# A change to a kernel

A Trainium2 kernel in raw Bass. Each change is traced through the code before it is run; then its result is given, and at the end why.

## The inputs

The reference program's inputs, by name, type and shape:

~~~text
L0_attn_x: float32 [8, 512, 128]
L0_attn_w_qkv: float32 [128, 384]
L0_attn_w_out: float32 [128, 128]
L0_attn_b_out: float32 [128]
L0_attn_mask_logits: float32 [5]
L0_ffn_Wr: float32 [8, 128]
L0_ffn_br: float32 [8]
L0_ffn_W1: float32 [8, 512, 128]
L0_ffn_b1: float32 [8, 512]
L0_ffn_W2: float32 [8, 128, 512]
L0_ffn_b2: float32 [8, 128]
L0_ffn_gamma: float32 [128]
L0_ffn_beta: float32 [128]
~~~

## The kernel

This version passes the check below. Parts that the changes do not touch are left out, as marked.

~~~python
from contextlib import ExitStack
import numpy as np
import concourse.bass as bass
from concourse import mybir
from concourse.alu_op_type import AluOpType as ALU
ACT = mybir.ActivationFunctionType
F32 = mybir.dt.float32
F32R = mybir.dt.float32r
BF16 = mybir.dt.bfloat16
I32 = mybir.dt.int32
U32 = mybir.dt.uint32
X = mybir.AxisListType.X
NB = 8
SCALE = 1.0 / np.sqrt(8.0)
# ... lines 15 to 20 left out
T_PV = LAG + 3
T_OE = T_PV + 7
# ... lines 23 to 30 stand in the diff
REGION = [512 * (hi - lo) for lo, hi in GROUPS]
# ... lines 32 to 48 stand in the diff
    def wait_ge(self, sem, n):
        if n > self.passed.get(id(sem), 0):
            self.engine.wait_ge(sem, n)
            self.passed[id(sem)] = n
def batch_at(G, offset):
    b, rest = divmod(G - offset, HS)
    return b if rest == 0 and 0 <= b < NB else None
# ... lines 56 to 58 left out
def tile_at(G, offset):
    i, rest = divmod(G - T_B - offset, 4)
    return i if rest == 0 and 0 <= i < ALL_TILES else None
# ... lines 62 to 65 left out
def ring_order():
    uses = []
    for G in TICKS:
# ... lines 69 to 71 left out
        for name, at in (("q", T_Q), ("k", T_K), ("v", T_V)):
# ... lines 73 to 76 left out
        for half in range(2):
            if batch_at(G, T_OUT + half) is not None:
                uses.append(("out", 2 * batch_at(G, T_OUT + half) + half))
        if batch_at(G, T_RANK) is not None:
            uses.append(("rank", batch_at(G, T_RANK)))
        if tile_at(G, T_XT) is not None:
            uses.append(("x", tile_at(G, T_XT)))
        if tile_at(G, T_ZT) is not None:
            uses.append(("z", tile_at(G, T_ZT)))
    return uses
def final_at(G, stage):
    return [b for b in range(NB) if G == C_AT[b] + C_APART[b // 6][stage]]
# ... lines 89 to 95 stand in the diff
        def psum(name, shape):
            return ctx.enter_context(nc.psum_tensor(name, shape, F32))
        def sem(name):
            return ctx.enter_context(nc.semaphore(name))
        def sems(name, n):
            return [sem(f"{name}{i}") for i in range(n)]
        def dram(name, shape, dt=F32):
            return nc.dram_tensor(name, shape, dt, kind="Internal").ap()
        pe, act, dve, pool, sp = nc.tensor, nc.scalar, nc.vector, nc.gpsimd, nc.sync
        d_first, d_v, d_out_w, d_rest, d_id = (sem(f"d_{n}") for n in ("first", "v", "out_w", "rest", "id"))
        d_raw, d_ws = sems("d_raw", 2), sem("d_ws")
        d_x = sems("d_x", 4)
        d_qw, d_q0, d_q1, d_ow, d_ol, d_dl, d_rw, d_rl = (
# ... lines 109 to 115 stand in the diff
        p_qk, p_v, p_mx, p_out, p_rank, p_x, p_z = (
            sem(f"p_{n}") for n in ("qk", "v", "mx", "out", "rank", "x", "z"))
# ... lines 118 to 133 stand in the diff
        ident = sb("ident", [128, 128])
        CW = sb("CW", [128, 136])
# ... lines 136 to 140 left out
        ga, be = sb("ga", [128, 128]), sb("be", [128, 128])
        brs = sb("brs", [128, 8])
# ... lines 143 to 152 stand in the diff
        W = [sb(f"W{i}", [128, 2048], F32R) for i in range(WB)]
        BT = [sb(f"BT{i}", [128, 5]) for i in range(WB)]
# ... lines 155 to 162 left out
        identR = sb("identR", [128, 128], F32R)
        Oe = sb("Oe", [128, 2, 512])
# ... lines 165 to 171 stand in the diff
        top = sb("top", [128, 4, 8])
        idx = sb("idx", [128, 4, 8], U32)
        idf = sb("idf", [128, 4, 2])
        gap = sb("gap", [128, 3, 4])
        oh = sb("oh", [128, 2, 4, 8])
# ... lines 177 to 193 stand in the diff
        xl = [qk0[:, 1024 + 512 * i:1024 + 512 * i + 512] for i in range(2)]
        hH = [qk0[:, 2048 + 512 * i:2048 + 512 * i + 512] for i in range(4)]
# ... lines 196 to 202 stand in the diff
        wqk_t, cm = Oc[:, 0:256], Oc[:, 256:384]
        qk_dram = [dram(f"qk_dram{i}", (4, 2, 3, 8, 2048)) for i in range(2)]
# ... lines 205 to 214 stand in the diff
        def over(ap):
            return ap.unsqueeze(2).to_broadcast([128, 4, 8])
        def over_t(ap, n, t=4):
            return ap.unsqueeze(1).to_broadcast([128, t, n])
        freed_by = {"t": s_exp, "q": s_qlo, "k": s_qlo, "v": s_vs, "mx": s_qt, "out": s_r, "rank": s_base,
# ... lines 220 to 226 stand in the diff
        def h_bank(n):
            return (psS[0][:, 0, :], psS[0][:, 1, :], psS[1][:, 0, :])[n % 3]
        def y_bank(i):
            return (psS[1][:, 1, :], psO[:])[i % 2]
        def sync_program():
            o = Once(sp)
            sp.dma_start(bs[:, 0:640], basis).then_inc(d_first, 16)
# ... lines 234 to 236 left out
            sp.dma_start(ident[:], ident_c).then_inc(d_id, 16)
            sp.dma_start(wvs[:], wv).then_inc(d_v, 16)
            sp.dma_start(CW[:, 0:128], center).then_inc(d_out_w, 16)
# ... lines 240 to 242 left out
            for e in range(2):
                sp.dma_start(rw[:, e, 0:512], w1T[:, 512 * e:512 * e + 512]).then_inc(d_raw[e], 16)
# ... lines 245 to 258 stand in the diff
                    if b >= 4:
                        o.wait_ge(s_xtb, b - 3)
                    sp.dma_start(xTs[b % 4][:], xT[:, 512 * b:512 * b + 512]).then_inc(d_x[b % 4], 16)
                for w, at in ((0, T_Q), (1, T_K)):
                    b = batch_at(G, at)
# ... lines 264 to 289 left out
                if (G - 14) % 16 == 0 and 0 <= e < 8:
                    o.wait_ge(s_wlo, 2 * e + 2)
                    sp.dma_start(ws[e], W[e % WB][:].bitcast(F32)).then_inc(d_ws, 16)
                    if e < 6:
                        sp.dma_start(rw[:, e % 2, 0:512], w1T[:, 512 * e + 1024:512 * e + 1536]
                                     ).then_inc(d_raw[e % 2], 16)
                        sp.dma_start(rw[:, e % 2, 512:1024], w2T[:, 512 * e + 1024:512 * e + 1536]
# ... lines 297 to 314 stand in the diff
                    b, g = divmod(n, 4)
                    o.wait_ge(s_oe, n + 1)
# ... lines 317 to 320 left out
                b = batch_at(G, T_OL)
# ... lines 322 to 335 left out
                if b is not None:
                    o.wait_ge(d_rw[b % 2], 16 * (b // 2 + 1))
                    o.wait_ge(s_tri, 1)
                    sp.dma_start(Dr[:], r_dram[b % 2].unsqueeze(1).to_broadcast([16, 8, 512])).then_inc(d_rl[b % 2], 16)
                i = tile_at(G, T_LOAD)
                if i is not None:
                    k = 0 if i < TILES[0] else 1
                    n = i - k * TILES[0]
                    if n == 0:
                        o.wait_ge(s_tab, 2 * (k + 1))
                        lo, hi = GROUPS[k]
                        for c in range(2):
                            o.wait_ge(d_send[c], 64 * hi)
                        o.wait_ge(d_fill, 16 * (2 + hi))
# ... lines 350 to 360 stand in the diff
                        o.wait_ge(s_ye, i - WB + 1)
                    sp.dma_start(W[i % WB][:].bitcast(F32),
# ... lines 363 to 375 stand in the diff
            for i in range(4):
                o.wait_ge(d_fin[i], 16 * NB // 4)
# ... lines 378 to 519 left out
        def scalar_program():
# ... lines 521 to 526 left out
            for G in TICKS:
# ... lines 528 to 547 left out
                if G == T_K + 1:
# ... lines 549 to 553 left out
                    act.copy(woX[:], psS[1][:, 0, 0:136]).then_inc(s_set, 1)
                n = group_at(G, T_OE)
                if n is not None:
# ... lines 557 to 559 left out
                    act.copy(Oe[:, n % 2, :], psO[:]).then_inc(s_oe, 1)
                b = batch_at(G, T_V)
                if b is not None:
                    o.wait_ge(p_v, b + 1)
                    o.wait_ge(s_ones, 4)
                    if b >= 2:
                        o.wait_ge(s_pv, 16 * (b - 1))
                    act.copy(V[b % 2][:, :, :, 0:8], bank("v", b)[:].rearrange("p (t h d) -> p t h d", t=4, h=16)
                             ).then_inc(s_vs, 1)
                for half in range(2):
                    b = batch_at(G, T_OUT + half)
# ... lines 571 to 577 stand in the diff
                                 ).then_inc(s_r, 1)
                b = batch_at(G, T_GAP)
                if b is not None:
                    o.wait_ge(s_gap, b + 1)
                    act.activation(gap[:, 1, :], gap[:, 0, :], ACT.Exp).then_inc(s_gexp, 1)
                i = tile_at(G, T_XT)
                if i is not None:
                    o.wait_ge(p_x, i + 1)
                    if i < 2:
                        o.wait_ge(s_t, 2 * STEPS)
                    else:
                        o.wait_ge(s_h, 4 * (i - 1))
                    act.copy(xh[i % 2], bank("x", i)[:]).then_inc(s_xh, 1)
                i = tile_at(G, T_YE)
                if i is not None:
                    o.wait_ge(s_y, 4 * i + 4)
                    if i < 2:
# ... lines 595 to 600 stand in the diff
                    i, c = divmod(n, 4)
                    o.wait_ge(s_h, n + 1)
# ... lines 603 to 606 left out
                    act.activation(hF[n % 3], h_bank(n), ACT.Relu, bias=BT[i % WB][:, c:c + 1]).then_inc(s_relu, 1)
                i = tile_at(G, T_ZT)
# ... lines 609 to 629 stand in the diff
            dve.memset(QK[0][:, 0, :].bitcast(F32), 0.0).then_inc(s_clear[0], 1)
            dve.memset(QK[0][:, 1, :].bitcast(F32), 1.0).then_inc(s_clear[0], 1)
            dve.memset(epsb[:], EPS).then_inc(s_eps, 1)
            o.wait_ge(s_sig, 1)
            dve.tensor_scalar(ml[:, 0:5], ml[:, 0:5], 1.0, None, ALU.add).then_inc(s_sig, 1)
            o.wait_ge(s_sig, 2)
            dve.reciprocal(ml[:, 0:5], ml[:, 0:5]).then_inc(s_sig, 1)
            o.wait_ge(s_sig, 3)
            o.wait_ge(d_first, 48)
            dve.tensor_scalar(cm, bs[:, 0:128], ml[:, 0:1], None, ALU.mult).then_inc(s_cm, 1)
            for f in range(1, 5):
                o.wait_ge(s_cm, f)
                dve.scalar_tensor_tensor(out=cm, in0=bs[:, 128 * f:128 * f + 128], scalar=ml[:, f:f + 1], in1=cm,
                                         op0=ALU.mult, op1=ALU.add).then_inc(s_cm, 1)
            for G in TICKS:
# ... lines 645 to 660 left out
                if b is not None:
# ... lines 662 to 664 left out
                    dve.reciprocal(Rc[:], Dc[:]).then_inc(s_rec, 1)
                b = batch_at(G, T_LN)
                if b is not None:
                    o.wait_ge(s_r, 2 * b + 2)
                    for t in range(4):
                        dve.bn_stats(stat[:, t, :], R[b % 2][:, t, 0:128]).then_inc(s_bn, 1)
                    o.wait_ge(s_bn, 4 * b + 4)
                    if b:
                        o.wait_ge(s_rs, 15 * b)
                    for t in range(4):
                        dve.bn_aggr(mvs[:, t, :], stat[:, t, :]).then_inc(s_mv, 1)
                    o.wait_ge(s_mv, 4 * b + 4)
                    dve.tensor_scalar(ve[:], mvs[:, :, 1], EPS, None, ALU.add).then_inc(s_rs, 1)
# ... lines 678 to 684 stand in the diff
                    dve.tensor_scalar(rs[:].bitcast(I32), rs[:].bitcast(I32), -1, MAGIC, ALU.mult, ALU.add
                                      ).then_inc(s_rs, 1)
                b = batch_at(G, T_ROUTE)
                if b is not None:
                    o.wait_ge(s_lg, 2 * b + 2)
                    for t in range(4):
                        dve.max(top[:, t, :], lg[:, t, :]).then_inc(s_top, 1)
                    o.wait_ge(s_top, 4 * b + 4)
                    if b:
                        o.wait_ge(s_gexp, b)
                    dve.tensor_tensor(gap[:, 0, :], top[:, :, 1], top[:, :, 0], ALU.subtract).then_inc(s_gap, 1)
                    for t in range(4):
                        dve.max_index(idx[:, t, :], top[:, t, :], lg[:, t, :]).then_inc(s_idx, 1)
                    o.wait_ge(s_idx, 4 * b + 4)
                    dve.tensor_copy(idf[:], idx[:, :, 0:2]).then_inc(s_idf, 1)
                    o.wait_ge(s_idf, b + 1)
                    if b:
                        o.wait_ge(s_one, 2 * b)
                    for c in range(2):
                        dve.tensor_tensor(oh[:, c], over(idf[:, :, c]), over_t(iota8, 8), ALU.is_equal).then_inc(s_oh, 1)
# ... lines 705 to 718 stand in the diff
                    o.wait_ge(p_rank, b + 1)
                    o.wait_ge(s_base, b + 1)
                    dve.tensor_tensor(pos[:], bank("rank", b)[:, 0:32].rearrange("p (t e) -> p t e", t=4),
                                      over_t(base[:, k, :], 8), ALU.add).then_inc(s_pos, 1)
                    o.wait_ge(s_pos, 5 * b + 1)
                    dve.tensor_tensor(base[:, k, :], bank("rank", b)[:, 32:40], base[:, k, :], ALU.add).then_inc(s_base, 1)
                    dve.tensor_tensor(sel[:], oh[:], pos[:].unsqueeze(1).to_broadcast([128, 2, 4, 8]), ALU.mult
                                      ).then_inc(s_pos, 1)
# ... lines 727 to 735 stand in the diff
                i = tile_at(G, T_XT)
# ... lines 737 to 748 stand in the diff
                    if n >= 4:
                        o.wait_ge(s_y, n - 3)
                    dve.tensor_copy(hH[n % 4], hF[n % 3]).then_inc(s_hh, 1)
# ... lines 752 to 784 stand in the diff
            lo, hi = GROUPS[k]
            before = (0, 11)[k]
# ... lines 787 to 789 left out
            o.wait_ge(s_base, 2 + hi - 1)
            dve.tensor_tensor(cnt, base[:, k, :], base0[:, k, :], ALU.subtract).then_inc(s_tcount, 1)
            done(1)
            dve.tensor_tensor(tcmp[:, 0:8, 0:most], cnt.unsqueeze(2).to_broadcast([128, 8, most]),
                              thr[:, 0:most].unsqueeze(1).to_broadcast([128, 8, most]), ALU.is_gt).then_inc(s_tcount, 1)
            done(2)
            dve.tensor_reduce(nt_e[:], tcmp[:, 0:8, 0:most], X, ALU.add).then_inc(s_tcount, 1)
            done(3)
            dve.tensor_tensor(tcmp[:, 0:8, :], lower.rearrange("p (a b) -> p a b", a=8), over_t(nt_e[:], 8, 8),
                              ALU.mult).then_inc(s_tcount, 1)
            done(4)
            dve.tensor_reduce(end_e[:], tcmp[:, 0:8, :], X, ALU.add).then_inc(s_tcount, 1)
# ... lines 802 to 812 left out
            dve.tensor_scalar(tab[k][:, 0, 0:nt_k], tsum[:, 0, 0:nt_k], 7.0, None, ALU.min).then_inc(s_tab, 1)
            dve.tensor_tensor(tsum[:, 1, 0:nt_k], iota[:, 0:nt_k], tsum[:, 1, 0:nt_k], ALU.subtract).then_inc(s_tcount, 1)
            dve.tensor_scalar(tsum[:, 0, 0:nt_k], tsum[:, 0, 0:nt_k], float(region), None, ALU.mult).then_inc(s_tcount, 1)
            done(11)
            dve.scalar_tensor_tensor(out=tab[k][:, 1, 0:nt_k], in0=tsum[:, 1, 0:nt_k], scalar=512.0,
                                     in1=tsum[:, 0, 0:nt_k], op0=ALU.mult, op1=ALU.add).then_inc(s_tab, 1)
        s_tcount = sem("s_tcount")
        def gpsimd_program():
            o = Once(pool)
            newton_done = 0
            for i in range(2):
                pool.memset(M[i][:].bitcast(F32), 0.0).then_inc(s_ones, 1)
            for i in range(2):
                pool.memset(QK[1][:, i, :].bitcast(F32), float(i)).then_inc(s_clear[1], 1)
            for i in range(2):
                pool.memset(V[i][:], 1.0).then_inc(s_ones, 1)
# ... lines 829 to 835 stand in the diff
                    m = M[n % 2][:].rearrange("q t (j r) -> q t j r", j=4)
                    neg = mx[n % 3][:].rearrange("q (t j) -> q t j", t=4)
# ... lines 838 to 840 left out
                    pool.tensor_copy(m[:, :, :, 24], neg).then_inc(s_mhi, 1)
# ... lines 842 to 848 stand in the diff
                if (G - 3) % 8 == 0 and 0 <= e < 8:
                    o.wait_ge(d_raw[e % 2], 32 * (e // 2 + 1))
                    if e >= WB:
                        o.wait_ge(d_ws, 16 * (e - WB + 1))
                    raw, hi = rw[:, e % 2, 512 * k:512 * k + 512], W[e % WB][:, 1024 * k:1024 * k + 512]
                    pool.tensor_copy(hi, raw).then_inc(s_whi, 1)
                    o.wait_ge(s_whi, 2 * e + k + 1)
                    pool.tensor_tensor(W[e % WB][:, 1024 * k + 512:1024 * k + 1024], raw, hi, ALU.subtract
                                       ).then_inc(s_wlo, 1)
                b = batch_at(G, T_XB)
                if b is not None:
# ... lines 860 to 863 left out
                    pool.tensor_scalar(xTb[:], xTs[b % 4][:], bo[:, 0:1], None, ALU.add).then_inc(s_xtb, 1)
# ... lines 865 to 873 left out
                if b is not None:
# ... lines 875 to 880 left out
                    o.wait_ge(s_rs, newton_done + 2)
                    pool.tensor_scalar(nt[:], nt[:], -0.5, 1.5, ALU.mult, ALU.add).then_inc(s_rs, 1)
                    o.wait_ge(s_rs, newton_done + 3)
                    pool.tensor_tensor(rs[:], rs[:], nt[:], ALU.mult).then_inc(s_rs, 1)
                    newton_done += 4
                b = batch_at(G, T_X1)
                if b is not None:
                    o.wait_ge(s_rs, 15 * b + 15)
                    if b:
                        o.wait_ge(s_idx, 4 * b)
                    pool.tensor_tensor(lg[:], R[b % 2][:, :, 128:136], over(rs[:]), ALU.mult).then_inc(s_lg, 1)
                    o.wait_ge(s_lg, 2 * b + 1)
                    pool.tensor_tensor(lg[:], lg[:], over_t(brs[:], 8), ALU.add).then_inc(s_lg, 1)
                    pool.tensor_tensor(X1[:, b], R[b % 2][:, :, 0:128],
                                       rs[:].unsqueeze(2).to_broadcast([128, 4, 128]), ALU.mult).then_inc(s_x1, 1)
                b = batch_at(G, T_ONE)
                if b is not None:
# ... lines 898 to 945 stand in the diff
        vector_program()
        gpsimd_program()
def _constants():
    n = np.arange(8)
    k = (n[:, None] - n[None, :]) % 8
    basis = np.zeros((128, 5, 128), np.float32)
    for f in range(5):
        c = np.cos(2 * np.pi * f * k / 8) / 8 * (1 if f in (0, 4) else 2)
        for g in range(4):
            for j in range(4):
                h = 4 * g + j
                for a in range(8):
# ... lines 958 to 976 stand in the diff
    a = {k: np.asarray(v) for k, v in inputs.items()}
# ... lines 978 to 981 left out
    arrays = {
        "x": x,
        "xT": x.reshape(4096, 128).T,
        "wqkvT": np.concatenate([wqkv[:, 0:128].T, wqkv[:, 128:256].T], axis=1),
        "wv": wqkv[:, 256:384],
        "w_outT": a["L0_attn_w_out"].T,
        "b_out": a["L0_attn_b_out"].reshape(128, 1),
# ... lines 989 to 991 left out
        "w1T": W1.reshape(4096, 128).T,
        "w2T": W2.transpose(0, 2, 1).reshape(32, 128, 128).transpose(1, 0, 2).reshape(128, 4096),
        "biasT": np.concatenate([b1.reshape(8, 4, 128).transpose(0, 2, 1), a["L0_ffn_b2"][:, :, None]], axis=2),
# ... lines 995 to 1000 stand in the diff
    args = [nc.dram_tensor(n, v.shape, mybir.dt.from_np(v.dtype), kind="ExternalInput").ap() for n, v in arrays.items()]
# ... lines 1002 to 1005 left out
~~~

## The check

Each version is built for the chip and then run in the instruction-level simulator with its race detector on. The run must end, and the outputs must be finite and agree with the reference within bounds. A version can fail by a data race, a semaphore race, a deadlock, NaN or inf, wrong values, a read of memory that it has not written, or a refusal by the build. The simulator fills memory that was never written with NaN and refuses most reads of bytes that still belong to an earlier tile. The race detector takes semaphore waits and drains, with what follows from them, as order. Queue order serves between TensorE's matmuls and transposes, except in the row-tile case below; on another engine it does not order a compute instruction's write after an earlier compute instruction's read, whatever the distance. It also counts as data races, when nothing orders them, two engines on one PSUM bank and 32-partition quadrant, reads included; two matmuls from different row tiles of one tiling mode into one bank and quadrant; and two Pool instructions in which different Q7 cores both read or both write the same 16 partitions, the cores being counted from each operand's start partition. A wait on an engine's compute instruction covers its earlier compute instructions. Most reads of SBUF or PSUM bytes last written under another tensor's name are refused, padding included.

## Change 1, to the kernel above

~~~diff
--- before.py
+++ after.py
@@ -23,8 +23,8 @@
 T_OL, T_REC, T_RB, T_XB = T_OE + 28, T_OE + 32, T_OE + 35, 60
 T_NORM, T_OUT, T_LN = 67, 69, 73
 T_NEWT, T_X1, T_ROUTE, T_GAP, T_W, T_ONE = 75, 79, 82, 83, 85, 85
-T_STAGE, T_RANK, T_SEND = 86, 88, 91
-T_TABLE = T_SEND + 7
+T_RANK, T_SEND = 88, 91
+T_TABLE, T_BETA = T_SEND + 7, T_SEND + 9
 GROUPS = ((0, 6), (6, 8))
 TILES = [(2 * 512 * (hi - lo) + 8 * 511) // 512 for lo, hi in GROUPS]
 SPARE = [n - 2 * (hi - lo) for n, (lo, hi) in zip(TILES, GROUPS)]
@@ -32,17 +32,15 @@
 ALL_TILES = sum(TILES)
 UNITS = 4 * ALL_TILES
 GROUP_OF = [0] * 6 + [1] * 2
-ROW = 132
 T_B = STEPS + T_PV - 1
 D_Y = 3
 T_XT, T_LOAD, T_YE, T_ZT = -3, -8, 4 + D_Y, 5 + D_Y
-C_AT = [T_B + 4 * (TILES[0] - 1) + T_ZT + 5 + 5 * k for k in range(6)] + [
-    T_B + 4 * (ALL_TILES - 1) + T_ZT + 4 + 3 * k for k in range(2)]
-C_STAGES = ("load", "sum", "beta", "sd0", "rs0", "norm0", "gamma", "bn1", "sd1", "rs1", "norm1", "store")
-C_APART = [dict(zip(C_STAGES, at)) for at in ((0, 4, 5, 6, 8, 10, 12, 15, 17, 19, 21, 23),
-                                              (0, 2, 2, 3, 3, 4, 5, 6, 7, 7, 8, 10))]
-G_END = C_AT[7] + 14
-XB, WB, ZB, AB = 6, 4, 3, 6
+C_AT = [T_B + 4 * (TILES[0] - 1) + T_ZT + 4 + 7 * k for k in range(6)] + [
+    T_B + 4 * (ALL_TILES - 1) + T_ZT + 2 + 3 * k for k in range(2)]
+C_STAGES = ("load", "sum", "sd0", "cent", "res", "sd1", "rs1", "norm1", "store")
+C_APART = [dict(zip(C_STAGES, at)) for at in ((0, 7, 8, 9, 11, 13, 14, 16, 18), (0, 1, 1, 2, 3, 3, 4, 4, 5))]
+G_END = C_AT[7] + 6
+XB, WB, ZB = 4, 4, 3
 class Once:
     def __init__(self, engine):
         self.engine, self.passed = engine, {}
@@ -89,7 +87,7 @@
 USES = ring_order()
 PLACE = {use: n for n, use in enumerate(USES)}
 def build_program(nc, x, xT, wqkvT, wv, w_outT, b_out, mlog, wrT, br, w1T, w2T, biasT, gamma, beta,
-                  basis, center, ident_c, tri_c, ids_c, base_c, trash_c, spare_c, table_c, out):
+                  basis, center, ident_c, tri_c, base_c, table_c, betaT, out):
     with ExitStack() as ctx:
         def sb(name, shape, dt=F32):
             return ctx.enter_context(nc.sbuf_tensor(name, shape, dt))
@@ -109,7 +107,7 @@
             sems(f"d_{n}", 2) for n in ("qw", "q0", "q1", "ow", "ol", "dl", "rw", "rl"))
         d_fill, d_send = sem("d_fill"), sems("d_send", 2)
         d_w, d_xb, d_yd = sems("d_w", WB), sems("d_xb", XB), sems("d_yd", ZB)
-        d_yc, d_fin = sems("d_yc", 3), sems("d_fin", 4)
+        d_yc, d_fin = sems("d_yc", 12), sems("d_fin", 4)
         s_ones, s_eps, s_idr, s_tri, s_zero, s_sig, s_cm, s_fold, s_set, s_whi, s_wlo = (
             sem(f"s_{n}") for n in ("ones", "eps", "idr", "tri", "zero", "sig", "cm", "fold", "set", "whi", "wlo"))
         s_clear = sems("s_clear", 2)
@@ -118,16 +116,16 @@
         s_s, s_max, s_t, s_exp, s_pv, s_oe = (sem(f"s_{n}") for n in ("s", "max", "t", "exp", "pv", "oe"))
         s_qhi, s_qlo, s_vs, s_qt, s_mhi, s_mlo, s_rec, s_xtb, s_on, s_r = (
             sem(f"s_{n}") for n in ("qhi", "qlo", "vs", "qt", "mhi", "mlo", "rec", "xtb", "on", "r"))
-        s_bn, s_mv, s_rs, s_x1, s_stg, s_lg, s_top, s_idx, s_idf, s_one, s_gap, s_gexp, s_den, s_wa = (
-            sem(f"s_{n}") for n in ("bn", "mv", "rs", "x1", "stg", "lg", "top", "idx", "idf", "one", "gap",
+        s_bn, s_mv, s_rs, s_x1, s_lg, s_top, s_idx, s_idf, s_one, s_gap, s_gexp, s_den, s_wa = (
+            sem(f"s_{n}") for n in ("bn", "mv", "rs", "x1", "lg", "top", "idx", "idf", "one", "gap",
                                     "gexp", "den", "wa"))
-        s_oh, s_ids, s_pos, s_base, s_tab = sem("s_oh"), sem("s_ids"), sem("s_pos"), sem("s_base"), sem("s_tab")
-        s_xh, s_xl, s_at, s_h, s_relu, s_hh, s_y, s_ye, s_z = (
-            sem(f"s_{n}") for n in ("xh", "xl", "at", "h", "relu", "hh", "y", "ye", "z"))
+        s_oh, s_pos, s_base, s_tab, s_nil = sem("s_oh"), sem("s_pos"), sem("s_base"), sem("s_tab"), sem("s_nil")
+        s_xh, s_xl, s_b2, s_h, s_relu, s_hh, s_y, s_ye, s_z = (
+            sem(f"s_{n}") for n in ("xh", "xl", "b2", "h", "relu", "hh", "y", "ye", "z"))
         s_hl = sem("s_hl")
-        s_f, s_nrm, s_x1b, s_gam, s_f2, s_fin = (
-            sem(f"s_{n}") for n in ("f", "nrm", "x1b", "gam", "f2", "fin"))
-        s_cbn, s_cmv, s_sd, s_crs, s_nm = (sems(f"s_{n}", 2) for n in ("cbn", "cmv", "sd", "crs", "nm"))
+        s_f, s_x1b, s_c0, s_cent, s_f2, s_nm, s_fin = (
+            sem(f"s_{n}") for n in ("f", "x1b", "c0", "cent", "f2", "nm", "fin"))
+        s_cbn, s_cmv, s_sd, s_crs = (sems(f"s_{n}", 2) for n in ("cbn", "cmv", "sd", "crs"))
         psS = [psum(f"psS{i}", [128, 2, 512]) for i in range(2)]
         psT = [psum(f"psT{i}", [128, 512]) for i in range(3)]
         psO = psum("psO", [128, 512])
@@ -143,10 +141,10 @@
         ml = sb("ml", [128, 8])
         epsb = sb("epsb", [128, 1])
         tri, ones = sb("tri", [128, 128], BF16), sb("ones", [128, 128], BF16)
-        IDS = sb("IDS", [128, 8, 2, 4], I32)
+        bT = sb("bT", [128, 1])
         base0, base = sb("base0", [128, 2, 8]), sb("base", [128, 2, 8])
         TC = sb("TC", [128, 8 + 64 + 19 + 8])
-        fill = sb("fill", [128, 4, ROW])
+        fill = sb("fill", [128, 512])
         QK = [sb(f"QK{i}", [128, 2, 2048], F32R) for i in range(2)]
         P = sb("P", [128, 12, 512])
         X1 = sb("X1", [128, 8, 4, 128])
@@ -165,7 +163,7 @@
         Oc, Dr, On = (sb(n, [128, 512]) for n in ("Oc", "Dr", "On"))
         Dc, Rc = sb("Dc", [128, 64]), sb("Rc", [128, 64])
         R = [sb(f"R{i}", [128, 4, 136]) for i in range(2)]
-        STG = [sb(f"STG{i}", [128, 2, 4, ROW]) for i in range(2)]
+        wt, posi = sb("wt", [128, 8, 2, 4]), sb("posi", [128, 8, 2, 4], I32)
         stat, mvs = sb("stat", [128, 4, 6]), sb("mvs", [128, 4, 2])
         ve, rs, nt = (sb(n, [128, 4]) for n in ("ve", "rs", "nt"))
         lg = sb("lg", [128, 4, 8])
@@ -177,17 +175,15 @@
         m01 = [sb(f"m01{i}", [128, 40], BF16) for i in range(2)]
         pos, sel = sb("pos", [128, 4, 8]), sb("sel", [128, 2, 4, 8])
         posf = sb("posf", [128, 8])
-        posi = [sb(f"posi{i}", [128, 2, 4], I32) for i in range(2)]
         nt_e, end_e = sb("nt_e", [128, 8]), sb("end_e", [128, 8])
         tcmp, tsum = sb("tcmp", [128, 19, 8]), sb("tsum", [128, 4, 19])
         tab = [sb(f"tab{i}", [128, 2, 19], I32) for i in range(2)]
-        XT = [sb(f"XT{i}", [128, 4, ROW]) for i in range(XB)]
-        spare = sb("spare", [128, 4], I32)
-        at_row = [sb(f"at_row{i}", [128, 4], I32) for i in range(AB)]
+        XT = [sb(f"XT{i}", [128, 4, 128]) for i in range(XB)]
         zt = [sb(f"zt{i}", [128, 4, 128]) for i in range(ZB)]
         cst = [sb(f"cst{i}", [128, 4, 6]) for i in range(2)]
         cmv = [sb(f"cmv{i}", [128, 4, 2]) for i in range(2)]
-        csd, crs, cnm = ([sb(f"{n}{i}", [128, 4]) for i in range(2)] for n in ("csd", "crs", "cnm"))
+        csd, crs = ([sb(f"{n}{i}", [128, 4]) for i in range(2)] for n in ("csd", "crs"))
+        cnm = sb("cnm", [128, 4])
         qk0 = QK[0][:].rearrange("p a b -> p (a b)")
         qk1 = QK[1][:].rearrange("p a b -> p (a b)")
         xh = [qk0[:, 512 * i:512 * i + 512] for i in range(2)]
@@ -196,7 +192,7 @@
         hL = [qk1[:, 512 * i:512 * i + 512] for i in range(4)]
         hF = [rw[:].rearrange("p a b -> p (a b)")[:, 512 * i:512 * i + 512] for i in range(3)]
         pf = P[:].rearrange("p a b -> p (a b)")
-        yc = [pf[:, 1024 * i:1024 * i + 1024].rearrange("p (t c d) -> p t c d", t=4, c=2) for i in range(3)]
+        yc = [pf[:, 1024 * i:1024 * i + 1024].rearrange("p (c t d) -> p c t d", c=2, t=4) for i in range(3)]
         F = [pf[:, 3072 + 512 * i:3072 + 512 * i + 512].rearrange("p (t d) -> p t d", t=4) for i in range(4)]
         yT = [pf[:, 5120 + 512 * i:5120 + 512 * i + 512] for i in range(2)]
         bs = Oe[:].rearrange("p a b -> p (a b)")
@@ -205,10 +201,8 @@
         o_dram = [dram(f"o_dram{i}", (4, 128, 512)) for i in range(2)]
         r_dram = [dram(f"r_dram{i}", (16, 512)) for i in range(2)]
         ws = dram("ws", (8, 128, 2048))
-        xs = [dram(f"xs{i}", (8 * REGION[i] + 512 * SPARE[i], ROW)) for i in range(2)]
-        yd = dram("yd", (2 * 4096 + 512 * ALL_TILES, 128))
+        xs, yd = ([dram(f"{n}{i}", (8 * REGION[i] + 512 * SPARE[i], 128)) for i in range(2)] for n in ("xs", "yd"))
         out_v = out.rearrange("b (t p) d -> b p t d", p=128)
-        yd_v = yd[0:8192, :].rearrange("(b t p c) d -> b p t c d", t=4, p=128, c=2)
         thr, lower, iota, iota8 = TC[:, 0:8], TC[:, 8:72], TC[:, 72:91], TC[:, 91:99]
         def rows(ap_row, n=128):
             return ap_row.partition_broadcast(n)
@@ -220,7 +214,7 @@
                     "x": s_xl, "z": s_z}
         def freed(use):
             name, n = use
-            count = {"q": 2 * n + 1, "k": 2 * n + 2, "rank": n + 2, "z": 4 * n + 4}.get(name, n + 1)
+            count = {"q": 2 * n + 1, "k": 2 * n + 2, "rank": n + 2}.get(name, n + 1)
             return freed_by[name], count
         def bank(name, n):
             return psT[PLACE[name, n] % 3]
@@ -245,14 +239,12 @@
                 sp.dma_start(rw[:, e, 512:1024], w2T[:, 512 * e:512 * e + 512]).then_inc(d_raw[e], 16)
             sp.dma_start(Dr[:, 0:128], tri_c).then_inc(d_rest, 16)
             sp.dma_start(brs[:], rows(br)).then_inc(d_rest, 16)
-            sp.dma_start(IDS[:].rearrange("p b c t -> p (b c t)"), ids_c).then_inc(d_rest, 16)
+            sp.dma_start(bT[:], betaT).then_inc(d_rest, 16)
             sp.dma_start(base0[:].rearrange("p g e -> p (g e)"), rows(base_c)).then_inc(d_rest, 16)
             sp.dma_start(TC[:], rows(table_c)).then_inc(d_rest, 16)
-            sp.dma_start(fill[:].rearrange("p a b -> p (a b)"), trash_c).then_inc(d_rest, 16)
-            sp.dma_start(spare[:], spare_c).then_inc(d_rest, 16)
             sp.dma_start(ga[:], rows(gamma)).then_inc(d_rest, 16)
             sp.dma_start(be[:], rows(beta)).then_inc(d_rest, 16)
-            row = expert = None
+            row, expert = [None] * ALL_TILES, None
             for G in TICKS:
                 b = batch_at(G, T_XIN)
                 if b:
@@ -297,18 +289,17 @@
                                      ).then_inc(d_raw[e % 2], 16)
                 if G in (44, 76):
                     i = G // 76
-                    o.wait_ge(d_rest, 144)
+                    o.wait_ge(s_nil, 1)
                     sp.dma_start(xs[i][8 * REGION[i]:, :].rearrange("(s p r) c -> p s (r c)", p=128, r=4),
-                                 fill[:].rearrange("p a b -> p (a b)").unsqueeze(1).to_broadcast(
-                                     [128, SPARE[i], 4 * ROW])).then_inc(d_fill, 16)
+                                 fill[:].unsqueeze(1).to_broadcast([128, SPARE[i], 512])).then_inc(d_fill, 16)
                 b = batch_at(G, 40)
                 if b is not None:
-                    o.wait_ge(d_rest, 144)
+                    o.wait_ge(s_nil, 1)
                     k = GROUP_OF[b]
                     r0 = 512 * (b - GROUPS[k][0])
                     dst = xs[k][0:8 * REGION[k], :].rearrange("(e w) c -> e w c", e=8)[:, r0:r0 + 512, :]
                     sp.dma_start(dst.rearrange("e (p r) c -> p e (r c)", r=4),
-                                 fill[:].rearrange("p a b -> p (a b)").unsqueeze(1).to_broadcast([128, 8, 4 * ROW])
+                                 fill[:].unsqueeze(1).to_broadcast([128, 8, 512])
                                  ).then_inc(d_fill, 16)
                 n = group_at(G, T_OE)
                 if n is not None:
@@ -350,11 +341,11 @@
                     if i == 0:
                         o.wait_ge(d_ws, 128)
                     expert = sp.value_load(tab[k][0:1, 0, n:n + 1], min_val=0, max_val=7)
-                    row = sp.value_load(tab[k][0:1, 1, n:n + 1], min_val=0, max_val=8 * REGION[k] + 512 * SPARE[k] - 512)
+                    row[i] = sp.value_load(tab[k][0:1, 1, n:n + 1], min_val=0, max_val=8 * REGION[k] + 512 * SPARE[k] - 512)
                     if i >= XB:
-                        o.wait_ge(d_yd[(i - XB) % ZB], 64 * ((i - XB) // ZB + 1))
+                        o.wait_ge(p_x, i - XB + 1)
                     sp.dma_start(XT[i % XB][:].rearrange("p r c -> p (r c)"),
-                                 xs[k][bass.ds(row, 512), :].rearrange("(p r) c -> p (r c)", r=4)
+                                 xs[k][bass.ds(row[i], 512), :].rearrange("(p r) c -> p (r c)", r=4)
                                  ).then_inc(d_xb[i % XB], 16)
                     if i >= WB:
                         o.wait_ge(s_y, 4 * (i - WB) + 4)
@@ -363,13 +354,12 @@
                                  ws[bass.ds(expert, 1)].rearrange("o p c -> p (o c)")).then_inc(d_w[i % WB], 16)
                     sp.dma_start(BT[i % WB][:], biasT[bass.ds(expert, 1)].rearrange("o p c -> p (o c)")
                                  ).then_inc(d_w[i % WB], 16)
-                for b in final_at(G, "load"):
-                    last = TILES[0] if b < 6 else ALL_TILES
-                    for k in range(ZB):
-                        o.wait_ge(d_yd[k], 64 * len([i for i in range(last) if i % ZB == k]))
-                    if b >= 3:
-                        o.wait_ge(s_f, 2 * (b - 2))
-                    sp.dma_start(yc[b % 3], yd_v[b]).then_inc(d_yc[b % 3], 16)
+                i = tile_at(G, T_ZT + 1)
+                if i is not None:
+                    k = 0 if i < TILES[0] else 1
+                    o.wait_ge(s_z, i + 1)
+                    sp.dma_start(yd[k][bass.ds(row[i], 512), :].rearrange("(p r) c -> p (r c)", r=4),
+                                 zt[i % ZB][:].rearrange("p r c -> p (r c)")).then_inc(d_yd[i % ZB], 16)
                 for b in final_at(G, "store"):
                     o.wait_ge(s_fin, 4 * (b + 1))
                     sp.dma_start(out_v[b], F[b % 4]).then_inc(d_fin[b % 4], 16)
@@ -571,7 +561,7 @@
                     if b is not None:
                         o.wait_ge(p_out, 2 * b + half + 1)
                         if b >= 2:
-                            o.wait_ge(s_stg, 2 * (b - 1))
+                            o.wait_ge(s_x1, b - 1)
                             o.wait_ge(s_lg, 2 * (b - 1))
                         act.copy(R[b % 2][:, 2 * half:2 * half + 2, :],
                                  bank("out", 2 * b + half)[:, 0:272].rearrange("p (t d) -> p t d", t=2)
@@ -595,6 +585,7 @@
                         o.wait_ge(s_pv, STEPS // 2)
                     else:
                         o.wait_ge(p_z, i - 1)
+                    o.wait_ge(s_b2, i + 1)
                     act.activation(yT[i % 2], y_bank(i), ACT.Identity, bias=BT[i % WB][:, 4:5]).then_inc(s_ye, 1)
                 n = G - T_B
                 if 0 <= n < UNITS:
@@ -609,21 +600,19 @@
                 if i is not None:
                     o.wait_ge(p_z, i + 1)
                     if i >= ZB:
-                        o.wait_ge(d_yd[i % ZB], 64 * (i // ZB))
-                    for r in range(4):
-                        act.mul(zt[i % ZB][:, r, :], bank("z", i)[:, 128 * r:128 * r + 128],
-                                XT[i % XB][:, r, 129:130]).then_inc(s_z, 1)
+                        o.wait_ge(d_yd[i % ZB], 16 * (i // ZB))
+                    act.copy(zt[i % ZB][:].rearrange("p r c -> p (r c)"), bank("z", i)[:]).then_inc(s_z, 1)
                 for k in range(2):
                     for b in final_at(G, ("sd0", "sd1")[k]):
                         o.wait_ge(s_cmv[k], 4 * b + 4)
                         o.wait_ge(s_eps, 1)
                         act.activation(csd[k][:], cmv[k][:, :, 1], ACT.Sqrt, bias=epsb[:]).then_inc(s_sd[k], 1)
-                    for b in final_at(G, ("norm0", "norm1")[k]):
-                        f = F[b % 4]
-                        o.wait_ge(s_nm[k], b + 1)
-                        for t in range(4):
-                            act.activation(f[:, t, :], f[:, t, :], ACT.Identity, bias=cnm[k][:, t:t + 1],
-                                           scale=crs[k][:, t:t + 1]).then_inc((s_nrm, s_fin)[k], 1)
+                for b in final_at(G, "norm1"):
+                    f = F[b % 4]
+                    o.wait_ge(s_nm, b + 1)
+                    for t in range(4):
+                        act.activation(f[:, t, :], f[:, t, :], ACT.Identity, bias=cnm[:, t:t + 1],
+                                       scale=crs[1][:, t:t + 1]).then_inc(s_fin, 1)
         def vector_program():
             o = Once(dve)
             dve.memset(On[:], 0.0).then_inc(s_zero, 1)
@@ -678,7 +667,6 @@
                     o.wait_ge(s_rs, 15 * b + 1)
                     if b:
                         o.wait_ge(s_x1, b)
-                        o.wait_ge(s_stg, 2 * b)
                     dve.tensor_scalar(rs[:].bitcast(I32), ve[:].bitcast(I32), 1, None, ALU.logical_shift_right
                                       ).then_inc(s_rs, 1)
                     o.wait_ge(s_rs, 15 * b + 2)
@@ -705,14 +693,11 @@
                 b = batch_at(G, T_W)
                 if b is not None:
                     o.wait_ge(s_gexp, b + 1)
-                    if b >= 2:
-                        o.wait_ge(d_send[b % 2], 128 * (b // 2))
                     dve.tensor_scalar(gap[:, 2, :], gap[:, 1, :], 1.0, None, ALU.add).then_inc(s_den, 1)
                     o.wait_ge(s_den, b + 1)
-                    dve.reciprocal(STG[b % 2][:, 0, :, 129], gap[:, 2, :]).then_inc(s_wa, 1)
+                    dve.reciprocal(wt[:, b, 0, :], gap[:, 2, :]).then_inc(s_wa, 1)
                     o.wait_ge(s_wa, 2 * b + 1)
-                    dve.tensor_tensor(STG[b % 2][:, 1, :, 129], gap[:, 1, :], STG[b % 2][:, 0, :, 129], ALU.mult
-                                      ).then_inc(s_wa, 1)
+                    dve.tensor_tensor(wt[:, b, 1, :], gap[:, 1, :], wt[:, b, 0, :], ALU.mult).then_inc(s_wa, 1)
                 b = batch_at(G, T_RANK)
                 if b is not None:
                     k = GROUP_OF[b]
@@ -727,9 +712,7 @@
                     o.wait_ge(s_pos, 5 * b + 2)
                     dve.tensor_reduce(posf[:], sel[:].rearrange("p c t e -> p (c t) e"), X, ALU.add).then_inc(s_pos, 1)
                     o.wait_ge(s_pos, 5 * b + 3)
-                    if b >= 2:
-                        o.wait_ge(d_send[b % 2], 128 * (b // 2))
-                    dve.tensor_copy(posi[b % 2][:].rearrange("p c t -> p (c t)"), posf[:]).then_inc(s_pos, 2)
+                    dve.tensor_copy(posi[:, b].rearrange("p c t -> p (c t)"), posf[:]).then_inc(s_pos, 2)
                 for k in range(2):
                     if G == HS * (GROUPS[k][1] - 1) + T_TABLE:
                         table(o, k)
@@ -737,12 +720,6 @@
                 if i is not None:
                     o.wait_ge(s_xh, i + 1)
                     dve.tensor_tensor(xl[i % 2], bank("x", i)[:], xh[i % 2], ALU.subtract).then_inc(s_xl, 1)
-                    o.wait_ge(d_xb[i % XB], 16 * (i // XB + 1))
-                    if i >= AB:
-                        o.wait_ge(d_yd[(i - AB) % ZB], 64 * ((i - AB) // ZB + 1))
-                    dve.scalar_tensor_tensor(out=at_row[i % AB][:], in0=spare[:], scalar=512 * i,
-                                             in1=XT[i % XB][:, :, 128].bitcast(I32), op0=ALU.add, op1=ALU.min
-                                             ).then_inc(s_at, 1)
                 n = G - T_B
                 if 0 <= n < UNITS:
                     o.wait_ge(s_relu, n + 1)
@@ -752,33 +729,73 @@
                     o.wait_ge(s_hh, n + 1)
                     dve.tensor_tensor(hL[n % 4], hF[n % 3], hH[n % 4], ALU.subtract).then_inc(s_hl, 1)
                 for b in final_at(G, "sum"):
-                    f = F[b % 4]
-                    o.wait_ge(d_yc[b % 3], 16 * (b // 3 + 1))
+                    f, y = F[b % 4], yc[b % 3]
+                    o.wait_ge(s_x1b, b + 1)
+                    o.wait_ge(s_wa, 2 * b + 2)
                     if b >= 4:
                         o.wait_ge(d_fin[b % 4], 16 * (b // 4))
-                    dve.tensor_tensor(f, yc[b % 3][:, :, 0, :], yc[b % 3][:, :, 1, :], ALU.add).then_inc(s_f, 1)
-                    o.wait_ge(s_f, 2 * b + 1)
-                    dve.tensor_tensor(f, f, X1[:, b], ALU.add).then_inc(s_f, 1)
-                    o.wait_ge(s_f, 2 * b + 2)
-                for k in range(2):
-                    for b in final_at(G, ("sum", "bn1")[k]):
-                        if k:
-                            o.wait_ge(s_f2, b + 1)
+                    def first(t):
+                        o.wait_ge(d_yc[4 * (b % 3) + t], 32 * (b // 3 + 1))
+                        dve.scalar_tensor_tensor(out=f[:, t, :], in0=y[:, 0, t, :], scalar=wt[:, b, 0, t:t + 1],
+                                                 in1=X1[:, b, t, :], op0=ALU.mult, op1=ALU.add).then_inc(s_f, 1)
+                    def second(t, n):
+                        o.wait_ge(s_f, 8 * b + n)
+                        dve.scalar_tensor_tensor(out=f[:, t, :], in0=y[:, 1, t, :], scalar=wt[:, b, 1, t:t + 1],
+                                                 in1=f[:, t, :], op0=ALU.mult, op1=ALU.add).then_inc(s_f, 1)
+                    def stats(t, n):
+                        o.wait_ge(s_f, 8 * b + n)
+                        dve.bn_stats(cst[0][:, t, :], f[:, t, :]).then_inc(s_cbn[0], 1)
+                    if b < 6:
                         for t in range(4):
-                            dve.bn_stats(cst[k][:, t, :], F[b % 4][:, t, :]).then_inc(s_cbn[k], 1)
-                        o.wait_ge(s_cbn[k], 4 * b + 4)
-                        if b:
-                            o.wait_ge(s_nm[k], b)
+                            first(t)
                         for t in range(4):
-                            dve.bn_aggr(cmv[k][:, t, :], cst[k][:, t, :]).then_inc(s_cmv[k], 1)
-                    for b in final_at(G, ("rs0", "rs1")[k]):
-                        o.wait_ge(s_sd[k], b + 1)
-                        if b:
-                            o.wait_ge((s_nrm, s_fin)[k], 4 * b)
-                        dve.reciprocal(crs[k][:], csd[k][:]).then_inc(s_crs[k], 1)
-                        o.wait_ge(s_crs[k], b + 1)
-                        dve.scalar_tensor_tensor(out=cnm[k][:], in0=cmv[k][:, :, 0], scalar=-1.0,
-                                                 in1=crs[k][:], op0=ALU.mult, op1=ALU.mult).then_inc(s_nm[k], 1)
+                            second(t, t + 1)
+                        for t in range(4):
+                            stats(t, 5 + t)
+                    else:
+                        for t in range(4):
+                            first(t)
+                            second(t, 2 * t + 1)
+                            stats(t, 2 * t + 2)
+                    o.wait_ge(s_cbn[0], 4 * b + 4)
+                    if b:
+                        o.wait_ge(s_cent, 4 * b)
+                        o.wait_ge(s_sd[0], b)
+                    for t in range(4):
+                        dve.bn_aggr(cmv[0][:, t, :], cst[0][:, t, :]).then_inc(s_cmv[0], 1)
+                for b in final_at(G, "res"):
+                    f = F[b % 4]
+                    o.wait_ge(s_sd[0], b + 1)
+                    if b:
+                        o.wait_ge(s_f2, 4 * b)
+                    dve.reciprocal(crs[0][:], csd[0][:]).then_inc(s_crs[0], 1)
+                    if b >= 6:
+                        o.wait_ge(s_cmv[0], 4 * b + 4)
+                        for t in range(4):
+                            dve.scalar_tensor_tensor(out=f[:, t, :], in0=f[:, t, :], scalar=cmv[0][:, t, 0:1], in1=ga[:],
+                                                     op0=ALU.subtract, op1=ALU.mult).then_inc(s_cent, 1)
+                    o.wait_ge(s_crs[0], b + 1)
+                    for t in range(4):
+                        o.wait_ge(s_cent, 4 * b + t + 1)
+                        dve.scalar_tensor_tensor(out=f[:, t, :], in0=f[:, t, :], scalar=crs[0][:, t:t + 1],
+                                                 in1=X1[:, b, t, :], op0=ALU.mult, op1=ALU.add).then_inc(s_f2, 1)
+                    for t in range(4):
+                        o.wait_ge(s_f2, 4 * b + t + 1)
+                        dve.bn_stats(cst[1][:, t, :], f[:, t, :]).then_inc(s_cbn[1], 1)
+                    o.wait_ge(s_cbn[1], 4 * b + 4)
+                    if b:
+                        o.wait_ge(s_nm, b)
+                        o.wait_ge(s_sd[1], b)
+                    for t in range(4):
+                        dve.bn_aggr(cmv[1][:, t, :], cst[1][:, t, :]).then_inc(s_cmv[1], 1)
+                for b in final_at(G, "rs1"):
+                    o.wait_ge(s_sd[1], b + 1)
+                    if b:
+                        o.wait_ge(s_fin, 4 * b)
+                    dve.reciprocal(crs[1][:], csd[1][:]).then_inc(s_crs[1], 1)
+                    o.wait_ge(s_crs[1], b + 1)
+                    dve.scalar_tensor_tensor(out=cnm[:], in0=cmv[1][:, :, 0], scalar=-1.0, in1=crs[1][:],
+                                             op0=ALU.mult, op1=ALU.mult).then_inc(s_nm, 1)
         def table(o, k):
             nt_k, region = TILES[k], REGION[k]
             most = region // 512
@@ -829,7 +846,7 @@
             pool.memset(ones[:], 1.0).then_inc(s_ones, 1)
             for i in range(2):
                 pool.memset(m01[i][:], 0.0).then_inc(s_ones, 1)
-                pool.memset(STG[i][:], 0.0).then_inc(s_ones, 1)
+            pool.memset(fill[:], 0.0).then_inc(s_nil, 1)
             for G in TICKS:
                 n = group_at(G, T_MX - 2)
                 if n is not None:
@@ -842,7 +859,7 @@
                     o.wait_ge(s_mhi, n + 1)
                     pool.tensor_tensor(m[:, :, :, 25], neg, m[:, :, :, 24], ALU.subtract).then_inc(s_mlo, 1)
                 if G == T_Q:
-                    o.wait_ge(d_rest, 144)
+                    o.wait_ge(d_rest, 112)
                     pool.tensor_copy(base[:], base0[:]).then_inc(s_base, 1)
                     pool.tensor_copy(tri[:], Dr[:, 0:128]).then_inc(s_tri, 1)
                 e, k = divmod((G - 3) // 8, 2)
@@ -898,48 +915,49 @@
                     o.wait_ge(s_oh, 2 * b + 2)
                     if b >= 2:
                         o.wait_ge(p_rank, b - 1)
-                    o.wait_ge(s_ones, 9)
+                    o.wait_ge(s_ones, 7)
                     pool.tensor_tensor(m01[b % 2][:, 0:32].rearrange("p (t e) -> p t e", t=4), oh[:, 0], oh[:, 1], ALU.add
                                        ).then_inc(s_one, 2)
-                    if b >= 2:
-                        o.wait_ge(d_send[b % 2], 128 * (b // 2))
-                    pool.tensor_copy(STG[b % 2][:, :, :, 128].bitcast(I32), IDS[:, b]).then_inc(s_ids, 1)
-                b = batch_at(G, T_STAGE)
-                if b is not None:
-                    for c in range(2):
-                        pool.tensor_tensor(STG[b % 2][:, c, :, 0:128], R[b % 2][:, :, 0:128],
-                                           rs[:].unsqueeze(2).to_broadcast([128, 4, 128]), ALU.mult).then_inc(s_stg, 1)
                 for q in range(4):
                     b = batch_at(G, T_SEND + q)
                     if b is not None:
                         k = GROUP_OF[b]
                         o.wait_ge(s_pos, 5 * b + 5)
-                        o.wait_ge(s_wa, 2 * b + 2)
-                        o.wait_ge(s_stg, 2 * b + 2)
-                        o.wait_ge(s_ids, b + 1)
+                        o.wait_ge(s_x1, b + 1)
                         o.wait_ge(d_fill, 16 * (3 + b))
                         for c in range(2):
                             pool.indirect_dma_start(
-                                xs[k], bass.IndirectOffsetOnAxis(posi[b % 2][:, c, q:q + 1], 0),
-                                STG[b % 2][:, c, q, :], None).then_inc(d_send[b % 2], 16)
-                i = tile_at(G, T_ZT)
+                                xs[k], bass.IndirectOffsetOnAxis(posi[:, b, c, q:q + 1], 0),
+                                X1[:, b, q, :], None).then_inc(d_send[b % 2], 16)
+                b = batch_at(G, T_BETA)
+                if b is not None:
+                    o.wait_ge(d_rest, 112)
+                    o.wait_ge(d_send[b % 2], 128 * (b // 2 + 1))
+                    pool.tensor_tensor(X1[:, b], X1[:, b], over_t(be[:], 128), ALU.add).then_inc(s_x1b, 1)
+                i = tile_at(G, T_XT)
                 if i is not None:
-                    o.wait_ge(s_at, i + 1)
-                    for r in range(4):
-                        o.wait_ge(s_z, 4 * i + r + 1)
-                        pool.indirect_dma_start(
-                            yd, bass.IndirectOffsetOnAxis(at_row[i % AB][:, r:r + 1], 0),
-                            zt[i % ZB][:, r, :], None).then_inc(d_yd[i % ZB], 16)
-                for b in final_at(G, "beta"):
-                    o.wait_ge(s_f, 2 * b + 2)
-                    pool.tensor_tensor(X1[:, b], X1[:, b], over_t(be[:], 128), ALU.add).then_inc(s_x1b, 1)
-                for b in final_at(G, "gamma"):
-                    f = F[b % 4]
-                    o.wait_ge(s_nrm, 4 * b + 4)
-                    pool.tensor_tensor(f, f, over_t(ga[:], 128), ALU.mult).then_inc(s_gam, 1)
-                    o.wait_ge(s_gam, b + 1)
-                    o.wait_ge(s_x1b, b + 1)
-                    pool.tensor_tensor(f, f, X1[:, b], ALU.add).then_inc(s_f2, 1)
+                    o.wait_ge(d_w[i % WB], 32 * (i // WB + 1))
+                    pool.tensor_tensor(BT[i % WB][:, 4:5], BT[i % WB][:, 4:5], bT[:], ALU.subtract).then_inc(s_b2, 1)
+                for b in final_at(G, "cent"):
+                    if b < 6:
+                        f = F[b % 4]
+                        o.wait_ge(s_cmv[0], 4 * b + 4)
+                        pool.tensor_tensor(f, f, cmv[0][:, :, 0:1].to_broadcast([128, 4, 128]), ALU.subtract
+                                           ).then_inc(s_c0, 1)
+                        o.wait_ge(s_c0, b + 1)
+                        pool.tensor_tensor(f, f, over_t(ga[:], 128), ALU.mult).then_inc(s_cent, 4)
+                for b in final_at(G, "load"):
+                    g = GROUP_OF[b]
+                    last = TILES[0] if b < 6 else ALL_TILES
+                    for k in range(ZB):
+                        o.wait_ge(d_yd[k], 16 * len([i for i in range(last) if i % ZB == k]))
+                    if b >= 3:
+                        o.wait_ge(s_f, 8 * (b - 2))
+                    for t in range(4):
+                        for c in range(2):
+                            pool.indirect_dma_start(
+                                yc[b % 3][:, c, t, :], None, yd[g],
+                                bass.IndirectOffsetOnAxis(posi[:, b, c, t:t + 1], 0)).then_inc(d_yc[4 * (b % 3) + t], 16)
         sync_program()
         tensor_program()
         scalar_program()
@@ -958,19 +976,13 @@
                     for d in range(8):
                         basis[8 * h + a, f, 32 * j + 4 * d + g] = c[a, d]
     p = np.arange(128)
-    ids = ((512 * np.arange(8)[None, :, None, None] + 128 * np.arange(4)[None, None, None, :]
-            + p[:, None, None, None]) * 2 + np.arange(2)[None, None, :, None]).astype(np.int32)
-    trash = np.zeros((128, 4, ROW), np.float32)
-    trash[:, :, 128] = np.array([1 << 20], np.int32).view(np.float32)
-    spare = (8192 + 4 * p[:, None] + np.arange(4)).astype(np.int32)
     base = np.array([[REGION[g] * e for e in range(8)] for g in range(2)], np.float32)
     lower = (n[None, :] <= n[:, None]).astype(np.float32)
     table = np.concatenate([512.0 * n, lower.reshape(-1), np.arange(19.0), 1.0 * n]).astype(np.float32)
     center = (np.eye(128) - 1.0 / 128).astype(np.float32)
     tri = (p[:, None] < p[None, :]).astype(np.float32)
     return {"basis": basis.reshape(128, 640), "center": center, "ident_c": np.eye(128, dtype=np.float32),
-            "tri_c": tri, "ids_c": ids.reshape(128, 64), "base_c": base.reshape(16),
-            "trash_c": trash.reshape(128, 4 * ROW), "spare_c": spare, "table_c": table}
+            "tri_c": tri, "base_c": base.reshape(16), "table_c": table}
 def kernel(**inputs):
     import concourse.bacc as bacc
     from concourse.bass_utils import run_bass_kernel_spmd
@@ -995,6 +1007,7 @@
         "gamma": a["L0_ffn_gamma"],
         "beta": a["L0_ffn_beta"],
         **const,
+        "betaT": a["L0_ffn_beta"].reshape(128, 1),
     }
     arrays = {f"in_{k}": np.ascontiguousarray(v) for k, v in arrays.items()}
     nc = bacc.Bacc("TRN2", target_bir_lowering=False, num_devices=1)
~~~

### Trace

1. The diff in order.
- Constants: T_STAGE, ROW and AB go, T_BETA comes, C_AT, C_STAGES, C_APART and G_END are rewritten, XB goes 6 to 4.
- Signature and semaphores: d_yc becomes 12, s_nil, s_b2, s_c0, s_cent arrive, s_nm is single, s_stg, s_ids, s_at, s_nrm, s_gam go.
- Buffers: IDS, STG, spare, at_row go; bT, wt and per-batch posi come; fill and XT rows shrink to 128; yc is c-major; xs and yd are pairs.
- `freed("z")` becomes n + 1.
- SP: d_rest loads, fill waits on s_nil, row list, XT wait on p_x, contiguous store to yd.
- ACT: R waits s_x1, the yT copy waits s_b2, z becomes one copy, norm0 goes.
- DVE: wt, posi, at_row removal, and new sum, res, rs1 stages.
- Pool: s_ones 7, sends from X1, beta add, BT subtract, cent, gathers.
- Host: constants removed, betaT added.

2. Setup counts. d_rest now has Dr, brs, bT, base0, TC, ga, be: 7 × 16 = 112, matching `o.wait_ge(d_rest, 112)`. s_ones: M 2, V 2, ones 1, m01 2 gives 7, matching. fill is written by one Pool memset with s_nil, and SP waits for 1. Closed on the printed lines.

3. X1 and sends. Pool writes X1[:, b] with s_x1, sends wait `s_x1, b + 1`, and beta waits `d_send[b % 2], 128 * (b // 2 + 1)`. Eight DMAs of 16 make 128 per batch, so batch 0 waits 128 and batch 7 waits 512. The Trainium skill says only the full count means that data landed, and this is the full count. Does beta overwrite a row still being sent? That wait closes it.

4. Is the algebra intact? Column 4 of BT becomes b2 − beta. The weights 1/(1+g) and g/(1+g) sum to 1, so the weighted pair carries −beta, which X1 + beta cancels; "res" then adds X1 + beta after gamma. BT: Pool waits d_w 32 per reuse (two DMAs), ACT waits s_b2, and the reload waits s_ye. Sound.

5. yd rows. TILES[0] = 10232 // 512 = 19, TILES[1] = 6136 // 512 = 11, ALL_TILES = 30. d_yd[k] gets 16 per tile. A store of tile i + 3 needs s_z from a copy that waited for store i, so one DMA is in flight per semaphore. XT is reused after `p_x, i - XB + 1`. The gathers use d_yc[4*(b%3)+t], two DMAs, 32 per use, reissued after s_f 8*(b−2), and the sum stage adds 8 to s_f. Counts agree.

6. Final tick table, with T_ZT = 5 + 3 = 8. C_AT[k] for k < 6 is T_B + 4·18 + 8 + 4 + 7k = T_B + 84 + 7k, so C_AT[5] = T_B + 119. C_AT[6] = T_B + 4·29 + 8 + 2 = T_B + 126, C_AT[7] = T_B + 129. Offsets for batch 5: sum 7, sd0 8, cent 9, res 11, sd1 13, rs1 14, norm1 16, store 18. Relative to T_B: sum 126, sd0 127, cent 128, res 130, sd1 132, rs1 133, norm1 135, store 137. For batch 6 (offsets 0, 1, 1, 2, 3, 3, 4, 4, 5): load 126, sum 127, sd0 127, res 129, sd1 129, rs1 130, norm1 130, store 131.

7. Do batches 0 to 4 stay in order? Batch 0: sum 91, res 95, rs1 98. Batch 1: sum 98, res 102. Batch 0's res precedes batch 1's sum, and `s_f2, 4 * b` for b = 1 asks for 4, given by batch 0 at 95. A middle trip, b = 4: res 123, asks 16, and batch 3's res at 116 supplied it. These close.

8. Does batch 6 at 127 pass its sum on DVE? Its gathers are issued by Pool at 126. It waits `s_cent, 4 * b` = 24 and `s_sd[0], b` = 6. Pool's cent for batch 5 at 128 needs s_cmv[0] 24, from DVE's sum at 126, and s_cent reaches 24. ACT's sd0 for batch 5 at 127 gives s_sd[0] 6. Separate engines supply both, so the sum completes and ACT's next sd0 brings s_sd[0] to 7.

9. DVE at 129 runs "res" for b = 6:
`o.wait_ge(s_sd[0], b + 1)` passes at 7.
`if b: o.wait_ge(s_f2, 4 * b)` asks for 24.
Who raises s_f2? Only the "res" block, `in1=X1[:, b, t, :] ... .then_inc(s_f2, 1)`, four per batch, on DVE itself. By 129 it has run for batches 0 to 4, so s_f2 = 20. Batch 5's res is at 130, behind this wait in the same DVE stream. `Once` does not drop the wait: the largest earlier s_f2 wait is `4 * b + t + 1` = 20 for b = 4, t = 3, and 24 > 20. Nothing on another engine touches s_f2, so DVE waits for its own later instruction.

10. Does the tick loop hide this? The TICKS definition is left out, but the scheme of `final_at(G, stage)` emits in increasing G; the old table had batch 5's rs1 at 110 + 19 = 129 and batch 6's sum at 128 + 2 = 130, in batch order. Under the new table the crossing is in the printed constants. A second sign: G_END = C_AT[7] + 6 = T_B + 135, while batch 5's store is at T_B + 137. If TICKS ends at G_END, that store is never issued and `o.wait_ge(d_fin[i], 32)` for i = 1 sees only 16. That part rests on an unseen line, but it also ends in a wait that never passes.

11. Remaining places. wt and posi are written once per batch, so their removed send waits are not needed. DVE's read of ga for b ≥ 6 follows s_x1b, which follows d_rest 112. cst[0] reuse up to batch 5 is covered through s_sd[0]. For batch 6 the stats overwrite cst[0] at 127, before DVE has itself waited on s_sd[0] 6. Is batch 5's bn_aggr read covered? No wait printed between the sum at 126 and those stats names s_cmv[0] or s_sd[0] at batch 5's value, so a write-after-read race is possible there too, of the same origin.

12. Weighing. The self-wait on s_f2 is certain on every schedule. The cst[0] overlap is possible as a reported race, and might be reported earlier if the detector reports before the stop. The forecast is a hang: DVE stops at batch 6's "res" wait for 24 with the semaphore at 20, and ACT, Pool and SP stall behind it.

Verdict before the run: it deadlocks (chance of passing: 4 in 100).

### Result

The version deadlocked.

~~~text
DeadlockException: Deadlock detected!
simulate(): machine quiescent with 19 timeline(s) still parked — deadlock:
  core 0 I-1578: parked on SemWait { wait: SyncWait { sync_type: semaphore, id: 228, ant_name: Some("s_fin"), wait_mode: sem_ge_imm, wait_value: Some(28), wait_reg: None }, receive_overhead_ns: 0 }
  core 0 I-7800: parked on SemWait { wait: SyncWait { sync_type: semaphore, id: 232, ant_name: Some("s_cmv1"), wait_mode: sem_ge_imm, wait_value: Some(28), wait_reg: None }, receive_overhead_ns: 8 }
  core 0 I-9911: parked on SemWait { wait: SyncWait { sync_type: semaphore, id: 226, ant_name: Some("s_f2"), wait_mode: sem_ge_imm, wait_value: Some(24), wait_reg: None }, receive_overhead_ns: 7 }
[cut]
~~~

## Trying a fix

Step 9 found it: `s_f2` parked at 24 is DVE in batch 6's "res". `s_cmv1` 28 is ACT's sd1 and `s_fin` 28 SP's store, both batch 6. The message is cut there. Spacing `7 * k` caused it; `5 * k` restores batch order and G_END's cover.

~~~diff
--- before.py
+++ after.py
@@ -36,5 +36,5 @@
 D_Y = 3
 T_XT, T_LOAD, T_YE, T_ZT = -3, -8, 4 + D_Y, 5 + D_Y
-C_AT = [T_B + 4 * (TILES[0] - 1) + T_ZT + 4 + 7 * k for k in range(6)] + [
+C_AT = [T_B + 4 * (TILES[0] - 1) + T_ZT + 4 + 5 * k for k in range(6)] + [
     T_B + 4 * (ALL_TILES - 1) + T_ZT + 2 + 3 * k for k in range(2)]
 C_STAGES = ("load", "sum", "sd0", "cent", "res", "sd1", "rs1", "norm1", "store")
~~~

Relative to T_B, batch 5 now has res 120, rs1 123 and store 127; batch 6 has sum 127, res 129 and G_END is 135. Batch 5's waits also cover the cst reuse of step 11. The closer spacing is the risk: each sum still follows the previous res by one tick, and each res the previous rs1 by two. A fault in the final values could have been hidden, but none shows in the printed lines. Chance of passing: 86 in 100.

The patched version passed the check.

The pass bears out the cause. The patch cures the fault in one line; it gives up the change's 7-tick spacing. The patched version was not run on a chip.

In the forecast, "each sum still follows the previous res by one tick" is false for batch 6: 127 follows 120. Its "res" at 129 likewise follows "rs1" at 123 by six, not two. "G_END's cover" rests on the left-out TICKS. `C_AT[6]` is still not tied to `C_AT[5]`.

## Why change 1 failed

The deciding rule comes from the code: one engine's stream cannot pass a wait whose only increments it issues later. Before the change, spacing 5 and the old offsets kept batch 5's DVE stages ahead of batch 6's. A chip would hang too; the Trainium skill's page on debugging hangs names unsatisfiable semaphore waits as a usual cause (not run).

The trace in hindsight. The trace's forecast was right. Step 9 decided it, on step 6's ticks.

Step 11 is false in "a write-after-read race is possible there too". Before batch 6's first `stats`, `second` waits `o.wait_ge(s_f, 8 * b + n)` at 49, met by `first(0)`, a DVE instruction issued after batch 5's `bn_aggr`; under the check such a wait covers earlier ones. Step 12 repeats the fault in "The cst[0] overlap is possible as a reported race".

Step 12 is false in "ACT, Pool and SP stall behind it" as to Pool. Its last printed batch wait, `s_f` at 8 × 5 = 40, is met by batches 0 to 4.

Step 10's `G_END` doubt (store at 137, end at 135) rests on the left-out TICKS, and the results leave it open. The patched version has that store at 127, with the end still at 135.

To carry over. When a change retunes the tick tables of a software pipeline with different offsets per batch group, compute each stage's tick for the last batch of one group and the first of the next, and check that every cumulative wait such as `4 * b` whose increments only the same engine issues still comes after them in that engine's stream. Where other engines issue them, check that their streams do not in turn wait on what comes behind this wait.
